# A change to a kernel

A Trainium2 kernel in raw Bass. Each change is traced through the code before it is run; then its result is given, and at the end why.

## The inputs

The reference program's inputs, by name, type and shape:

~~~text
x: float32 [64, 64, 128]
ctx_1024: float32 [64, 64, 128]
mask_SxS2_ik0: int32 [64, 64]
mask_Bx1x1xS2_if1: int32 [64, 1, 1, 64]
L0_xattn_sa_wq: float32 [128, 128]
L0_xattn_sa_bq: float32 [128]
L0_xattn_sa_wk: float32 [128, 128]
L0_xattn_sa_bk: float32 [128]
L0_xattn_sa_wv: float32 [128, 128]
L0_xattn_sa_bv: float32 [128]
L0_xattn_sa_wo: float32 [128, 128]
L0_xattn_sa_bo: float32 [128]
L0_xattn_ca_wq: float32 [128, 128]
L0_xattn_ca_bq: float32 [128]
L0_xattn_ca_wk: float32 [128, 128]
L0_xattn_ca_bk: float32 [128]
L0_xattn_ca_wv: float32 [128, 128]
L0_xattn_ca_bv: float32 [128]
L0_xattn_ca_wo: float32 [128, 128]
L0_xattn_ca_bo: float32 [128]
L0_xattn_ff_w1: float32 [128, 512]
L0_xattn_ff_b1: float32 [512]
L0_xattn_ff_w2: float32 [512, 128]
L0_xattn_ff_b2: float32 [128]
L0_xattn_g1: float32 [128]
L0_xattn_b1: float32 [128]
L0_xattn_g2: float32 [128]
L0_xattn_b2: float32 [128]
L0_xattn_g3: float32 [128]
L0_xattn_b3: float32 [128]
L0_ffn_ln1_g: float32 [128]
L0_ffn_ln1_b: float32 [128]
L0_ffn_ln2_g: float32 [128]
L0_ffn_ln2_b: float32 [128]
L0_ffn_mha_wq: float32 [2, 128, 16, 8]
L0_ffn_mha_bq: float32 [2, 16, 8]
L0_ffn_mha_wk: float32 [2, 128, 16, 8]
L0_ffn_mha_bk: float32 [2, 16, 8]
L0_ffn_mha_wv: float32 [2, 128, 16, 8]
L0_ffn_mha_bv: float32 [2, 16, 8]
L0_ffn_mha_wo: float32 [2, 16, 8, 128]
L0_ffn_mha_bo: float32 [2, 128]
L0_ffn_mha_rw: float32 [128, 2]
L0_ffn_mha_rb: float32 [2]
L0_ffn_ffn_rw: float32 [128, 8]
L0_ffn_ffn_rb: float32 [8]
L0_ffn_fw1: float32 [8, 128, 256]
L0_ffn_fw2: float32 [8, 256, 128]
~~~

## The kernel

This version passes the check below. Parts that the changes do not touch are left out, as marked.

~~~python
from contextlib import ExitStack
import concourse.bass as bass
from concourse import mybir
from concourse.alu_op_type import AluOpType as ALU
ACT = mybir.ActivationFunctionType
AX = mybir.AxisListType
F32 = mybir.dt.float32
BF16 = mybir.dt.bfloat16
I32 = mybir.dt.int32
P = 128
B, S, D = 64, 64, 128
H, DK = 16, 8
GB = 8
NS = 2
NIT = B // GB // NS
T = GB * S
NT = T // P
NPAIR = GB // 2
HALF = H // 2
NJJ = HALF // 2
VW = DK + 1
VB = H * VW
NFF = 512 // P
NE, NC = 8, 256 // P
NA = 4
MASKED = -(2.0 ** 30)
SCALE = float(DK) ** -0.5
ADD, SUB, MUL = ALU.add, ALU.subtract, ALU.mult
CORES = ((0, 0), (1, 0), (0, 1), (1, 1), (0, 2), (0, 3), (1, 2), (1, 3))
NP = NPAIR * len(CORES)
NSLOT = 3
POOL_CST = 8 + NS + 3 + 4 + 2 * 3 + 4 + 4 + 2 + 2
DVE_CST = 22
GAINS = (1, 2, 2, 3, 0, 0, 0)
HEAVY = ("stats", "norm", "v", "mix", "logits", "probs", "mean")
GENERAL = [f"G{i}" for i in range(7 - 2 * NSLOT)]
SLOT_BANKS = {f"X{i}": divmod(i, 2) for i in range(4)}
BANKS = GENERAL + list(SLOT_BANKS)
COPIES = {"turn": 1, "q": 1, "k": 2, "v": 4, "wo": 1, "mix": NT, "h": 1, "fo": 1, "logits": 1, "eh": 1, "eo": NT}
OUTSIDE = (1, 2, 3)
EPS = (1e-5,) * 5 + (1e-6,) * 2
class Signal:
    def __init__(self, sem, per_step, before):
        self.sem, self.per, self.before = sem, per_step, before
    def at(self, it, n):
        return it * self.per + (self.before + n)
def experts(s, of):
    units = [("eh", s, (of[0], c)) for c in range(NC)]
    for e in of:
        if e + 1 in of:
            units += [("eh", s, (e + 1, c)) for c in range(NC)]
        units.append(("eo", s, e))
    return units + [("fin", s, 0)] * (NE - 1 in of)
def schedule():
    order, banks = [], list(GENERAL)
    waiting = {"T": [], "N": []}
    def norm(s, k):
        return [("stats", s, k), None, None, ("norm", s, k)] + [("gain", s, (k, i)) for i in range(GAINS[k])]
    def kv(s, a):
        return [("k", s, a), ("v", s, a)]
    def start(s):
        return norm(s, 0) + [("turn", s, 0), ("q", s, 0), ("turn", s, 1)] + kv(s, 0)
    def after_self(s):
        return [("wo", s, 0)] + norm(s, 1) + [("turn", s, 2), ("q", s, 1)]
    def after_cross(s):
        return ([("wo", s, 1)] + norm(s, 2) + [("turn", s, 3)] + [("h", s, c) for c in range(NFF)] + [("fo", s, 0)]
                + norm(s, 3) + norm(s, 4) + norm(s, 5)
                + [("turn", s, 4), ("mean", s, 0), ("logits", s, 0), ("probs", s, 0)])
    def after_mixed(s):
        return [("mix", s, 1)] + norm(s, 6) + [("turn", s, 5), ("mean", s, 1), ("logits", s, 1), ("probs", s, 1)]
    def place(unit):
        bank = None
        if unit[0] in COPIES:
            bank = banks.pop(0)
            banks.append(bank)
        order.append((*unit, bank))
    def side(todo, heavy=True):
        if todo and todo[0] and todo[0][0] in HEAVY and not heavy:
            return
        unit = todo.pop(0) if todo else None
        if unit:
            place(unit)
            if todo and todo[0] and todo[0][0] == "gain" and unit[0] != "gain":
                place(todo.pop(0))
    def gap(chain, filler):
        assert not any(waiting.values())
        banks[:] = GENERAL + list(SLOT_BANKS)
        chain, filler = [u for u in chain if u], list(filler)
        total, n = len(filler), len(chain)
        while chain or filler:
            side(chain)
            while filler and (total - len(filler)) * n < (n - len(chain)) * total:
                side(filler)
        banks[:] = GENERAL
    def period(new, todo, late):
        t, n = (waiting[u].pop() if waiting[u] else None for u in ("T", "N"))
        if t is not None:
            order.append(("T", None, t, None))
        if n is not None:
            order.append(("N", None, n, None))
        side(todo)
        if new is not None:
            order.append(("S", 0, new, None))
        side(todo)
        if n is not None:
            order.append(("O", None, n, None))
        todo[:0] = late
        if t is not None:
            order.append(("H", None, t, None))
        if new is not None:
            order.append(("S", 1, new, None))
            waiting["T"].append(new)
        side(todo, heavy=False)
        if t is not None:
            order.append(("W", None, t, None))
            waiting["N"].append(t)
        side(todo, heavy=False)
    def core(k, early, late=()):
        todo = list(early)
        for i in range(NPAIR):
            period(NPAIR * k + i, todo, list(late) if i == 1 else [])
        return todo
    def flush(todo):
        while any(waiting.values()):
            period(None, todo, [])
    def rest(todo):
        for unit in todo:
            if unit:
                place(unit)
    first, last = experts(1, range(NE // 2)), experts(1, range(NE // 2, NE))
    gap(start(0), first)
    rest(core(0, start(1)))
    rest(core(1, kv(0, 1), after_self(0)))
    rest(core(2, kv(1, 1), after_self(1)))
    a = core(3, [], after_cross(0))
    flush(a)
    gap(a + [("q", 0, 2)] + kv(0, 2), last)
    place(("fetch", 0, 0))
    b = core(4, [("q", 0, 3)] + kv(0, 3), after_cross(1))
    rest(core(5, b + [("q", 1, 2)] + kv(1, 2), [("mix", 0, 0)]))
    a = core(6, [("q", 1, 3)] + kv(1, 3), after_mixed(0))
    a = core(7, a, [("mix", 1, 0)])
    flush(a)
    gap(a + after_mixed(1), experts(0, range(NE)))
    return order
class Banks:
    def __init__(self, order):
        self.of, self.filled, self.copied = {}, dict.fromkeys(BANKS, 0), dict.fromkeys(BANKS, 0)
        self.after = []
        for unit, s, arg, bank in order:
            if bank:
                self.of[unit, s, arg] = (bank, self.filled[bank], self.copied[bank])
                self.filled[bank] += 1
                self.copied[bank] += COPIES[unit]
            self.after.append(dict(self.copied))
        self.experts = [(s, arg) for unit, s, arg, _ in order if unit == "eo"]
def build(nc, x, ctx_in, mask_sa, mask_ca, w, out):
# ... lines 158 to 162 left out
    with ExitStack() as stack:
        def sb(name, shape, dt=F32):
            return stack.enter_context(nc.sbuf_tensor(name, shape, dt))
        def sbs(name, shape, dt=F32, n=NS):
            return [sb(f"{name}_{i}", shape, dt) for i in range(n)]
        def sem(name, per_step):
            s = Signal(stack.enter_context(nc.semaphore(name)), per_step, int(per_step > 0))
            if per_step:
                primed.append(s.sem)
            return s
        def sems(name, per_step):
            return [sem(f"{name}_{i}", per_step) for i in range(NS)]
# ... lines 175 to 180 left out
        spread = sb("spread", [64, 2, P], BF16)
# ... lines 182 to 184 left out
        wq = sb("wq", [P, NA, D])
        wk = sb("wk", [P, NA, D])
        wv = sb("wv", [P, NA, D])
        wo = sb("wo", [P, NA, D])
        bq = sb("bq", [P, NA])
        bk = sb("bk", [P, 2, NA])
        b_in = sb("b_in", [P, 2, NA])
        half_of = sb("half_of", [P, 2])
        by_8 = sb("by_8", [P, H])
        bv = sb("bv", [P, NA, D])
        bo = sb("bo", [P, NA, D])
        gcol = sb("gcol", [P, 4])
        bcol = sb("bcol", [P, 4])
        grow = sb("grow", [P, 3, D])
        brow = sb("brow", [P, 3, D])
        w1 = sb("w1", [P, NFF, P])
        b1 = sb("b1", [P, NFF])
        w2 = sb("w2", [P, NFF, D])
        b2 = sb("b2", [P, D])
# ... lines 204 to 233 left out
        qt = sbs("qt", [P, T])
        qd = sbs("qd", [P, HALF, T])
# ... lines 236 to 245 left out
        psS = [stack.enter_context(nc.psum_tensor(f"psS{i}", [P, 1024], F32)) for i in range(NSLOT)]
        psG = {b: stack.enter_context(nc.psum_tensor(f"ps{b}", [P, 512], F32)) for b in GENERAL}
        psT = stack.enter_context(nc.psum_tensor("psT", [P, 512], F32))
# ... lines 249 to 252 left out
        pool_cst, dve_cst, act_cst, pe_cst = sem("pool_cst", 0), sem("dve_cst", 0), sem("act_cst", 0), sem("pe_cst", 0)
# ... lines 254 to 257 left out
        stats, meanvar, hat = sems("stats", 7 * NT), sems("meanvar", 7 * NT), sems("hat", 7 * NT)
        pw = sems("pw", 4 * 2 + 3 * 3)
        PW = (0, 2, 5, 8, 11, 13, 15, 17)
        residual = sems("residual", 5)
        x1_steps, acc_init = sems("x1_steps", 3), sems("acc_init", 2 * NT)
        nsummed, nbcast = sems("nsummed", 2), sems("nbcast", 2)
        rt, rt_exp = sems("rt", 5 + 5 + 9), sems("rt_exp", 2)
        fin_ready = sems("fin_ready", 1)
        QD = 16 * HALF
        qd_in = sems("qd_in", QD * len(CORES) // 2)
        scored, turned, maxed = sem("scored", 2 * NP), sem("turned", 2 * NP), sem("maxed", NP)
        max_t, max_q, max_d = sem("max_t", NP), sem("max_q", 2 * NP), sem("max_d", NP)
        shifted, exped, pved = sem("shifted", NP), sem("exped", NP), sem("pved", NP)
        inverted, normed = sem("inverted", NP), sem("normed", 2 * NP)
        o_ps, o_sb = sem("o_ps", NP), sem("o_sb", 2 * NP)
        core_of = {c: k for k, c in enumerate(CORES)}
        def full(it, key):
            bank, f, _ = uses.of[key]
            return filled[bank].sem, filled[bank].at(it, f + 1)
        def out_of(it, key, n=None):
            bank, _, c = uses.of[key]
            return copied[bank].sem, copied[bank].at(it, c + (COPIES[key[0]] if n is None else n))
        def latest(keys, but=()):
            by_bank = {uses.of[key][0]: key for key in keys}
            return [key for b, key in by_bank.items() if b not in but]
        def done(it, signal, n):
            return signal.sem, signal.at(it, max(n, 0))
        def spread_in(it, k):
            return done(it, qd_in[k % 2], QD * (k // 2 + 1))
        block = stack.enter_context(nc.Block())
        tiles = "(t p) d -> p t d"
        def rep(ap, n):
            return ap.rearrange("(a n) -> a n", a=1).broadcast_to([P, n])
        def col(ap):
            return ap.rearrange("(p a) -> p a", a=1)
# ... lines 293 to 322 left out
        N_CST = 16 * len(loads)
# ... lines 324 to 328 left out
        def _(sp):
            nonlocal uses
            uses = step_uses
            def fetch(s, group):
                rows = bass.ts(group, T)
                sp.dma_start(xt[s][:, :, :], x_rows[rows, :].rearrange(tiles, p=P)).then_inc(x_in[s].sem, 16)
                sp.dma_start(ct[s][:, :, :], ctx_rows[rows, :].rearrange(tiles, p=P)).then_inc(ctx_ready[s].sem, 16)
            def fetch_mask(s, group):
                sp.dma_start(pm_int[:, :], pm_rows[:, bass.ts(group, T)].broadcast_to([P, T])).then_inc(pm_in[s].sem, 16)
            for s in primed:
                sp.sem_inc(s, 1)
            sp.dma_start(m_int[:, :], mask_sa).then_inc(mask_in.sem, 16)
            fetch(0, 0)
            fetch_mask(0, 0)
            for dst, src in loads:
                sp.dma_start(dst, src).then_inc(cst_in.sem, 16)
            def q(it, s, a):
                k = core_of[s, a]
                sp.wait_ge(*out_of(it, ("q", s, a)))
                sp.nop(nofuse=True)
                sp.wait_ge(*done(it, scored, 2 * NPAIR * (k - 1)))
                for j in range(HALF):
                    r = slice(2 * DK * j, 2 * DK * (j + 1))
                    sp.dma_start(qd[k % 2][r, j, :], qt[k % 2][r, :])\
                        .then_inc(qd_in[k % 2].sem, 16)
            def fin_(it, s, _):
                rows = bass.ts(NIT + it - 1 if s else it, T)
                sp.wait_ge(*done(it, fin_ready[s], 1))
                sp.nop(nofuse=True)
                sp.dma_start(out_rows[rows, :].rearrange(tiles, p=P), acc[s][:, :, :]).then_inc(stored[s].sem, 16)
            with sp.Fori(0, NIT) as it:
                sp.wait_ge(*done(it, x1_steps[1], 0))
                sp.nop(nofuse=True)
                fetch(1, NIT + it)
                sp.wait_ge(*done(it, pm_ready[0], 4))
                sp.nop(nofuse=True)
                fetch_mask(1, NIT + it)
                for unit, s, arg, _ in order:
                    if unit == "q":
                        q(it, s, arg)
                    if unit == "fin":
                        fin_(it, s, arg)
                    if unit == "fetch":
                        sp.wait_ge(*done(it, x1_steps[0], 3))
                        sp.nop(nofuse=True)
                        fetch(0, it + 1)
                        fetch_mask(0, it + 1)
            uses = end_uses
            for unit, s, arg, _ in end:
                if unit == "fin":
                    fin_(NIT, s, arg)
            for s in range(NS):
                sp.wait_ge(*done(NIT, stored[s], 16 * s))
        NO_GROUP = [ft[1][5], acc[1], x1[1], wsel[1]]
        @block.gpsimd
        def _(pool):
# ... lines 385 to 388 left out
            for t, value in fills:
                pool.memset(t[tuple(slice(None) for _ in t.shape)], value).then_inc(pool_cst.sem, 1)
            n = len(fills)
            pool.wait_ge(pool_cst.sem, n)
# ... lines 393 to 399 left out
            pool.affine_select(out=earlier[:, :, :], in_=earlier[:, :, :], compare_op=ALU.is_gt, fill=0.0, base=0,
                               pattern=[[1, NE], [-1, NE]], channel_multiplier=0).then_inc(pool_cst.sem, 1)
            pool.affine_select(out=spread[:, :, :].rearrange("p b (g k) -> p b g k", g=2),
                               in_=spread[:, :, :].rearrange("p b (g k) -> p b g k", g=2),
# ... lines 404 to 415 left out
                               compare_op=ALU.is_ge, fill=0.0, base=15,
                               pattern=[[16, 2], [32, 2], [0, S]], channel_multiplier=-1).then_inc(pool_cst.sem, 1)
            pool.affine_select(out=by_8[:, :], in_=by_8[:, :], compare_op=ALU.is_ge, fill=0.0, base=DK - 1,
                               pattern=[[DK, H]], channel_multiplier=-1).then_inc(pool_cst.sem, 1)
            pool.wait_ge(pool_cst.sem, n + 2)
            pool.wait_ge(cst_in.sem, N_CST)
            pool.tensor_tensor(out=bo[:, 1, :], in0=bo[:, 1, :], in1=brow[:, 0, :], op=ADD).then_inc(pool_cst.sem, 1)
            pool.tensor_tensor(out=b2[:, :], in0=b2[:, :], in1=brow[:, 1, :], op=ADD).then_inc(pool_cst.sem, 1)
            pool.wait_ge(pool_cst.sem, POOL_CST)
            def stats_(it, s, k):
                if k in OUTSIDE:
                    pool.wait_ge(*done(it, meanvar[s], NT * (k + 1)))
                    pool.tensor_tensor(out=rs[s][:, 1, :], in0=mv[s][:, :, 1], in1=half_pow[:, :], op=ALU.pow)\
                        .then_inc(pw[s].sem, 1)
                else:
                    pool.wait_ge(*done(it, pw[s], PW[k] + 1))
                    pool.tensor_tensor(out=rs[s][:, 0, :], in0=rs[s][:, 1, :], in1=mhalf_pow[:, :], op=ALU.pow)\
                        .then_inc(pw[s].sem, 1)
            def gain(it, s, step):
                k, i = step
                with_bias = (bo[:, 0, :], bo[:, 1, :], b2[:, :], brow[:, 2, :])[k]
                row = with_bias if i or not k else grow[:, k - 1, :]
                dst, signal, n = (x1[s], x1_steps[s], i) if k == 3 else (resid[s], residual[s], (0, 1, 3)[k] + i)
                if i == 0:
                    pool.wait_ge(*done(it, hat[s], NT * (k + 1)))
                else:
                    pool.wait_ge(*done(it, signal, n))
                pool.tensor_tensor(
                    out=dst[:, :, :], in0=dst[:, :, :] if i else hats[s][k][:, :, :],
                    in1=xt[s][:, :, :] if i == 2 else row.unsqueeze(1).broadcast_to([P, NT, D]),
                    op=MUL if k and i == 0 else ADD).then_inc(signal.sem, 1)
            def T_(it, _, n):
                pool.wait_ge(*done(it, max_q, 2 * n + 2))
                pool.wait_ge(*done(it, shifted, n - 1))
                pool.tensor_tensor(
                    out=dd[:, n % 2, :].rearrange("p (c q) -> p c q", q=32),
                    in0=heads_eq[:, :].unsqueeze(2).broadcast_to([64, 16, 32]),
                    in1=m2[:, n % 2, :].unsqueeze(1).broadcast_to([64, 16, 32]), op=MUL).then_inc(max_d.sem, 1)
            def fin_(it, s, _):
                pool.wait_ge(*out_of(it, ("eo", s, NE - 1)))
                pool.tensor_tensor(out=acc[s][:, :, :], in0=acc[s][:, :, :], in1=x1[s][:, :, :], op=ADD)\
                    .then_inc(fin_ready[s].sem, 1)
            mine = {"stats": stats_, "gain": gain, "T": T_, "fin": fin_}
            with pool.Fori(0, NIT) as it:
                for unit, s, arg, _ in order:
                    if unit in mine:
                        mine[unit](it, s, arg)
            uses = end_uses
            for unit, s, arg, _ in end:
                if unit in mine:
                    mine[unit](NIT, s, arg)
        @block.scalar
        def _(act):
# ... lines 469 to 472 left out
            act.activation(q_any[:, :].rearrange("p (b q) -> p b q", q=S),
                           psT[:, 0:S].unsqueeze(1).broadcast_to([P, GB, S]), ACT.Copy).then_inc(act_cst.sem, 1)
            act.wait_ge(pe_cst.sem, 4)
            act.activation(wo[:, :, :].rearrange("p a n -> p (a n)"), psG[:, :], ACT.Copy).then_inc(act_cst.sem, 1)
            act.wait_ge(dve_cst.sem, DVE_CST)
            def bank(key):
                b = uses.of[key][0]
                return bank_of[b], copied[b].sem
            def turn(it, s, i):
                src, sem_ = bank(("turn", s, i))
                act.wait_ge(*full(it, ("turn", s, i)))
                if i < 2:
                    act.activation(ft[s][i][:, :], src, ACT.Copy).then_inc(sem_, 1)
                else:
                    act.activation(ft[s][i][:, :], src, ACT.Identity, bias=bcol[:, i - 2:i - 1],
                                   scale=gcol[:, i - 2:i - 1]).then_inc(sem_, 1)
            def q(it, s, a):
                if a == 0:
                    return
                k = core_of[s, a]
                src, sem_ = bank(("q", s, a))
                act.wait_ge(*full(it, ("q", s, a)))
                act.wait_ge(*spread_in(it, k - 2))
                act.activation(qt[k % 2][:, :], src, ACT.Identity, bias=bq[:, a:a + 1]).then_inc(sem_, 1)
            def k_(it, s, a):
                if a == 1:
                    return
                k = core_of[s, a]
                src, sem_ = bank(("k", s, a))
                act.wait_ge(*full(it, ("k", s, a)))
                act.wait_ge(*done(it, scored, 2 * NPAIR * (k - 1)))
                for gg in range(2):
                    act.activation(kst[k % 2][:, :, gg, :], src.rearrange("p (b k) -> p b k", k=S), ACT.Identity,
                                   bias=bk[:, gg, a:a + 1], scale=half_of[:, gg:gg + 1]).then_inc(sem_, 1)
            def H_(it, _, n):
                act.wait_ge(*done(it, shifted, n + 1))
                act.wait_ge(*done(it, pved, n - 1))
                act.activation(pr[:, n % 2, :, :].rearrange("p b c -> p (b c)"), psS[n % NSLOT][:, :], ACT.Exp,
                               scale=SCALE).then_inc(exped.sem, 1)
            def O_(it, _, n):
                k, i = divmod(n, NPAIR)
                act.wait_ge(*done(it, o_ps, n + 1))
                if k >= 2:
                    s, a = CORES[k - 2]
                    act.wait_ge(*full(it, ("mix", s, a - 2) if a > 1 else ("wo", s, a)))
                for jj in range(2):
                    act.activation(o2[k % 2][64 * jj:64 * jj + 64, 2 * i:2 * i + 2, :],
                                   psT[0:64, 0:256].rearrange("p (b j q) -> p b j q", b=2, j=2)[:, :, jj, :],
                                   ACT.Copy).then_inc(o_sb.sem, 1)
            def h(it, s, c):
                src, sem_ = bank(("h", s, c))
                act.wait_ge(*full(it, ("h", s, c)))
                for key in latest([("fo", 0, 0)] if s else [], (uses.of["h", s, c][0],)):
                    act.wait_ge(*full(it, key))
                act.activation(ht[:, c, :], src, ACT.Relu, bias=b1[:, c:c + 1]).then_inc(sem_, 1)
            def mean(it, s, k):
                act.wait_ge(*done(it, nsummed[s], k + 1))
                act.activation(nbc[s][:, :, :], nsum[s][:, :].unsqueeze(2).broadcast_to([P, GB, S]), ACT.Copy,
                               scale=1.0 / S).then_inc(nbcast[s].sem, 1)
            def logits(it, s, k):
                ne = (2, NE)[k]
                act.wait_ge(*done(it, rt[s], 5 * k + 2))
                act.activation(ex_l[s][:, :, 0:ne], lg[s][:, :, 0:ne], ACT.Exp).then_inc(rt_exp[s].sem, 1)
# ... lines 536 to 558 left out
        def _(dve):
            nonlocal uses
            uses = step_uses
            dve.memset(ones_row[:, :], 1.0).then_inc(dve_cst.sem, 1)
            dve.wait_ge(pool_cst.sem, POOL_CST)
            for gg in range(2):
                dve.tensor_copy(eye_bf[:, gg, :], ident[0:S, 0:S]).then_inc(dve_cst.sem, 1)
            dve.tensor_copy(perm_q.rearrange("p (j g d) -> p g j d", g=2, d=DK),
                            ident[:, :].rearrange("p (g j d) -> p g j d", g=2, d=DK)).then_inc(dve_cst.sem, 1)
            for gg in range(2):
                dve.tensor_copy(
                    perm_o.rearrange("p (j t g d) -> p g t j d", j=2, t=NJJ, d=DK)[:, gg],
                    ident[:, :].rearrange("p (g t j d) -> p g t j d", g=2, t=NJJ, d=DK)[:, gg])\
                    .then_inc(dve_cst.sem, 1)
            dve.tensor_reduce(half_of[:, :], by_8[:, :].rearrange("p (j g) -> p g j", g=2), axis=AX.X, op=ADD)\
                .then_inc(dve_cst.sem, 1)
            dve.wait_ge(mask_in.sem, 16)
            dve.tensor_scalar(m_open[:, :], m_int[:, :], 0.0, None, ALU.not_equal).then_inc(dve_cst.sem, 1)
            dve.wait_ge(dve_cst.sem, 8)
            dve.tensor_reduce(q_open[:, :], m_open[:, :], axis=AX.X, op=ALU.max).then_inc(dve_cst.sem, 1)
            dve.wait_ge(dve_cst.sem, 9)
            dve.tensor_scalar(q_diag[:, :], ident[0:S, 0:S], q_open[:, 0:1], None, MUL).then_inc(dve_cst.sem, 1)
            dve.wait_ge(cst_in.sem, N_CST)
            for i, dst in enumerate((wq, wk)):
                for a in range(NA):
                    dve.tensor_copy(dst[:, a, :].rearrange("p (j g d) -> p g j d", g=2, d=DK),
                                    raw[:, i, a, :].rearrange("p (g j d) -> p g j d", g=2, d=DK))\
                        .then_inc(dve_cst.sem, 1)
            dve.wait_ge(pe_cst.sem, 1)
            dve.tensor_scalar(mask_t[:, :], psG[0:S, 0:S], 1.0, -MASKED, SUB, MUL).then_inc(dve_cst.sem, 1)
            dve.wait_ge(pe_cst.sem, 3)
            dve.tensor_copy(bq[:, :], psT[:, 0:NA]).then_inc(dve_cst.sem, 1)
            for gg in range(2):
                dve.tensor_scalar(bk[:, gg, :], psT[:, NA:2 * NA], half_of[:, gg:gg + 1], None, MUL)\
                    .then_inc(dve_cst.sem, 1)
            dve.wait_ge(act_cst.sem, 2)
            dve.wait_ge(dve_cst.sem, DVE_CST)
            def bank(key):
                b = uses.of[key][0]
                return bank_of[b], copied[b].sem
            def source(s, k):
                return (xt[s], res[s], res[s], res[s], x1[s], hats[s][4], acc[s])[k]
            def stats_(it, s, k):
                if k == 0:
                    dve.wait_ge(*done(it, x_in[s], 16))
                elif k < 3:
                    dve.wait_ge(*out_of(it, ("wo", s, k - 1)))
                elif k == 3:
                    dve.wait_ge(*out_of(it, ("fo", s, 0)))
                elif k == 4:
                    dve.wait_ge(*done(it, x1_steps[s], 3))
                elif k == 5:
                    dve.wait_ge(*done(it, hat[s], 5 * NT))
                else:
                    dve.wait_ge(*out_of(it, ("mix", s, 1)))
                for t in range(NT):
                    dve.bn_stats(st[s][:, t, :], source(s, k)[:, t, :]).then_inc(stats[s].sem, 1)
                dve.wait_ge(*done(it, stats[s], NT * (k + 1)))
                dve.nop(nofuse=True)
                for t in range(NT):
                    dve.bn_aggr(mv[s][:, t, :], st[s][:, t, :]).then_inc(meanvar[s].sem, 1)
                if k not in OUTSIDE:
                    dve.wait_ge(*done(it, meanvar[s], NT * (k + 1)))
                    dve.tensor_scalar(rs[s][:, 1, :], mv[s][:, :, 1], EPS[k], None, ADD).then_inc(pw[s].sem, 1)
            def norm_(it, s, k):
                if k in OUTSIDE:
                    dve.wait_ge(*done(it, pw[s], PW[k] + 1))
                    dve.tensor_scalar(rs[s][:, 1, :], rs[s][:, 1, :], EPS[k], None, ADD).then_inc(pw[s].sem, 1)
                    dve.wait_ge(*done(it, pw[s], PW[k] + 2))
                    dve.reciprocal(rs[s][:, 0, :], rs[s][:, 1, :]).then_inc(pw[s].sem, 1)
# ... lines 629 to 632 left out
                if k == 0:
# ... lines 634 to 637 left out
                    for gg in range(2):
                        dve.tensor_scalar(pm_bias[s][:, :, gg, :], pm_int[0:1, :].rearrange("p (b k) -> p b k", k=S),
                                          0.0, MASKED, ALU.is_equal, MUL).then_inc(pm_ready[s].sem, 1)
            def q(it, s, a):
                if a:
                    return
                k = core_of[s, 0]
                src, sem_ = bank(("q", s, 0))
                dve.wait_ge(*full(it, ("q", s, 0)))
                dve.wait_ge(*spread_in(it, k - 2))
                dve.scalar_tensor_tensor(out=qt[k % 2][:, :], in0=src, scalar=bq[:, 0:1], in1=q_any[:, :], op0=ADD,
                                         op1=MUL).then_inc(sem_, 1)
            def k_(it, s, a):
                if a != 1:
                    return
                k = core_of[s, 1]
                src, sem_ = bank(("k", s, 1))
                dve.wait_ge(*full(it, ("k", s, 1)))
                dve.wait_ge(*done(it, scored, 2 * NPAIR * (k - 1)))
                for gg in range(2):
                    dve.scalar_tensor_tensor(
                        out=kst[k % 2][:, :, gg, :], in0=src.rearrange("p (b k) -> p b k", k=S),
                        scalar=bk[:, gg, 1:2], in1=pm[s][:, gg, :].rearrange("p (b k) -> p b k", k=S), op0=ADD,
                        op1=MUL).then_inc(sem_, 1)
            def v(it, s, a):
                k = core_of[s, a]
                src_, sem_ = bank(("v", s, a))
                dve.wait_ge(*full(it, ("v", s, a)))
                dve.wait_ge(*done(it, pved, NPAIR * (k - 2)))
                for c in range(2):
                    for gg in range(2):
# ... lines 669 to 671 left out
                        dve.tensor_tensor(out=vb[k % 3][64 * gg:64 * gg + 64, c:GB:2, gg, :, 0:DK],
                                          in0=src[:, :, gg, :, :],
                                          in1=bias.unsqueeze(1).broadcast_to([64, NT, HALF, DK]), op=ADD)\
                            .then_inc(sem_, 1)
            def S_(it, c, n):
                dve.wait_ge(*done(it, scored, 2 * n + c + 1))
                if c == 0:
                    dve.wait_ge(*done(it, maxed, n))
                dve.transpose(tr[:, 512 * c:512 * c + 512], psS[n % NSLOT][:, 512 * c:512 * c + 512])\
                    .then_inc(turned.sem, 1)
                if c == 1:
                    dve.wait_ge(*done(it, turned, 2 * n + 2))
                    dve.wait_ge(*done(it, max_t, n - 1))
                    dve.tensor_reduce(rmax[:, n % 2, :], tr[:, :].rearrange("p (c k) -> p c k", k=32), axis=AX.X,
                                      op=ALU.max).then_inc(maxed.sem, 1)
            def T_(it, _, n):
                dve.wait_ge(*done(it, max_t, n + 1))
                dve.wait_ge(*done(it, max_d, n - 1))
                for gg in range(2):
                    src = psT[0:32, 256 + 64 * gg:320 + 64 * gg].rearrange("p (k q) -> p q k", k=2)
                    dve.tensor_reduce(m2[32 * gg:32 * gg + 32, n % 2, :], src, axis=AX.X, op=ALU.max)\
                        .then_inc(max_q.sem, 1)
            def N_(it, _, n):
                o = psS[n % NSLOT][:, 0:2 * VB].rearrange("p (c j v) -> p c j v", j=2, v=VW)
                dve.wait_ge(*done(it, pved, n + 1))
                dve.reciprocal(rd[:, n % 2, :], o[:, :, :, DK]).then_inc(inverted.sem, 1)
                dve.wait_ge(*done(it, inverted, n + 1))
                dve.wait_ge(*done(it, o_ps, n - 1))
                for jj in range(2):
                    r = slice(64 * jj, 64 * jj + 64)
                    dve.tensor_tensor(
                        out=on[r, n % 2, :, :].rearrange("p b (c d) -> p (b c) d", d=DK), in0=o[r, :, jj, 0:DK],
                        in1=rd[r, n % 2, :].rearrange("p (c j) -> p c j", j=2)[:, :, jj].unsqueeze(2)
                        .broadcast_to([64, 16, DK]), op=MUL).then_inc(normed.sem, 1)
            def wo_(it, s, a):
                src, sem_ = bank(("wo", s, a))
                dve.wait_ge(*full(it, ("wo", s, a)))
                dve.wait_ge(*done(it, residual[s], 2 * a + 1))
                dve.tensor_tensor(out=res[s][:, :, :], in0=src.rearrange("p (t d) -> p t d", d=D),
                                  in1=resid[s][:, :, :], op=ADD).then_inc(sem_, 1)
            def fo(it, s, _):
                src, sem_ = bank(("fo", s, 0))
                dve.wait_ge(*full(it, ("fo", s, 0)))
                dve.wait_ge(*done(it, residual[s], 5))
                dve.tensor_tensor(out=res[s][:, :, :], in0=src.rearrange("p (t d) -> p t d", d=D),
                                  in1=resid[s][:, :, :], op=ADD).then_inc(sem_, 1)
            def mix(it, s, m):
                src, sem_ = bank(("mix", s, m))
                dve.wait_ge(*full(it, ("mix", s, m)))
                if m:
                    dve.wait_ge(*out_of(it, ("mix", s, 0)))
                else:
                    dve.wait_ge(*done(it, acc_init[s], 2 * NT))
                for t in range(NT):
                    dve.scalar_tensor_tensor(out=acc[s][:, t, :], in0=src[:, P * t:P * t + P],
                                             scalar=p1[s][:, t, m:m + 1], in1=acc[s][:, t, :], op0=MUL, op1=ADD)\
                        .then_inc(sem_, 1)
            def mean(it, s, k):
                dve.wait_ge(*out_of(it, ("turn", s, 4 + k)))
                dve.tensor_reduce(nsum[s][:, :], ft[s][4 + k][:, :].rearrange("p (b s) -> p b s", s=S), axis=AX.X,
                                  op=ADD).then_inc(nsummed[s].sem, 1)
            def logits(it, s, k):
                ne, rb, n = (2, NE)[k], (rb1, rb2)[k], 5 * k
# ... lines 735 to 744 left out
            def probs(it, s, k):
# ... lines 746 to 778 left out
                dve.wait_ge(*done(it, rt[s], n + 4))
                dve.tensor_reduce(l, beats[:, :, :, :], axis=AX.X, op=ADD).then_inc(rt[s].sem, 1)
                dve.wait_ge(*done(it, rt[s], n + 5))
                dve.scalar_tensor_tensor(out=ws, in0=l, scalar=2.0, in1=p, op0=ALU.is_lt, op1=MUL)\
                    .then_inc(rt[s].sem, 1)
                dve.wait_ge(*done(it, rt[s], n + 6))
                dve.tensor_reduce(m, ws, axis=AX.X, op=ADD).then_inc(rt[s].sem, 1)
                dve.wait_ge(*done(it, rt[s], n + 7))
                dve.reciprocal(m, m).then_inc(rt[s].sem, 1)
# ... lines 788 to 791 left out
            def eo(it, s, e):
                src, sem_ = bank(("eo", s, e))
                dve.wait_ge(*full(it, ("eo", s, e)))
                if e:
                    dve.wait_ge(*out_of(it, ("eo", s, e - 1)))
                for t in range(NT):
                    dve.scalar_tensor_tensor(out=acc[s][:, t, :], in0=src[:, P * t:P * t + P],
                                             scalar=wsel[s][:, t, e:e + 1], in1=acc[s][:, t, :], op0=MUL, op1=ADD)\
                        .then_inc(sem_, 1)
            mine = {"stats": stats_, "norm": norm_, "q": q, "k": k_, "v": v, "S": S_, "T": T_, "N": N_, "wo": wo_,
                    "fo": fo, "mix": mix, "mean": mean, "logits": logits, "probs": probs, "eo": eo}
            with dve.Fori(0, NIT) as it:
                for unit, s, arg, _ in order:
                    if unit in mine:
                        mine[unit](it, s, arg)
            uses = end_uses
            for unit, s, arg, _ in end:
                if unit in mine:
                    mine[unit](NIT, s, arg)
        @block.tensor
        def _(pe):
            nonlocal uses
            uses = step_uses
            pe.wait_ge(dve_cst.sem, 10)
            pe.wait_ge(pool_cst.sem, POOL_CST)
            pe.transpose(psG[0:S, 0:S], m_open[:, :], ident[0:S, 0:S]).then_inc(pe_cst.sem, 1)
            pe.matmul(psT[:, 0:S], ones[0:S, :], q_diag[:, :], start=True, stop=True).then_inc(pe_cst.sem, 1)
            pe.wait_ge(cst_in.sem, N_CST)
            pe.wait_ge(act_cst.sem, 1)
            pe.matmul(psT[:, 0:2 * NA], perm_q, b_in[:, :, :].rearrange("p i a -> p (i a)"), start=True, stop=True)\
                .then_inc(pe_cst.sem, 1)
            pe.wait_ge(dve_cst.sem, 19)
            pe.matmul(psG[:, :], perm_o, raw[:, 2, :, :].rearrange("p a n -> p (a n)"), start=True, stop=True)\
                .then_inc(pe_cst.sem, 1)
            pe.wait_ge(act_cst.sem, 2)
            pe.wait_ge(dve_cst.sem, DVE_CST)
            pairs = [0]
            def bank(it, key, *inputs):
                b, _, c = uses.of[key]
                pe.wait_ge(*done(it, copied[b], c))
                for other in latest(inputs, (b,)):
                    pe.wait_ge(*out_of(it, other))
                if b in SLOT_BANKS:
                    pe.wait_ge(*done(it, normed, 2 * pairs[0]))
                return bank_of[b], filled[b].sem
            def turn(it, s, i):
                src = (hats[s][0], ct[s], hats[s][1], hats[s][2], hats[s][5], hats[s][6])[i]
                dst, sem_ = bank(it, ("turn", s, i))
                if i == 1:
                    pe.wait_ge(*done(it, ctx_ready[s], 16))
                else:
                    pe.wait_ge(*done(it, hat[s], NT * (1, 0, 2, 3, 6, 7)[i]))
                for t in range(NT):
                    last = pe.transpose(dst[:, P * t:P * t + P], src[:, t, :], ident[:, :])
                last.then_inc(sem_, 1)
            def q(it, s, a):
                i = (0, 2, 4, 4)[a]
                dst, sem_ = bank(it, ("q", s, a), ("turn", s, i))
                pe.matmul(dst, wq[:, a, :], ft[s][i][:, :], start=True, stop=True).then_inc(sem_, 1)
            def k_(it, s, a):
                i = (0, 1, 4, 4)[a]
                dst, sem_ = bank(it, ("k", s, a), ("turn", s, i))
                pe.matmul(dst, wk[:, a, :], ft[s][i][:, :], start=True, stop=True).then_inc(sem_, 1)
            def v(it, s, a):
                i = (0, 1, 4, 4)[a]
                dst, sem_ = bank(it, ("v", s, a), ("turn", s, i))
                for t in range(NT):
                    last = pe.matmul(dst[:, P * t:P * t + P], ft[s][i][:, P * t:P * t + P], wv[:, a, :],
                                     start=True, stop=True)
                last.then_inc(sem_, 1)
            def S_(it, c, n, at):
                k, i = divmod(n, NPAIR)
                s, a = CORES[k]
                pairs[0] = n + 1
                if c == 0:
                    shared = [b for b, (slot, _) in SLOT_BANKS.items() if slot == n % NSLOT]
                    if i == 0:
                        pe.wait_ge(*spread_in(it, k))
                        for key in latest([("k", s, a)], shared):
                            pe.wait_ge(*out_of(it, key))
                        if a == 1:
                            pe.wait_ge(*done(it, pm_ready[s], 4))
                    for b in shared:
                        pe.wait_ge(*done(it, copied[b], at.get(b, 0)))
                    pe.wait_ge(*done(it, normed, 2 * (n - NSLOT + 1)))
                b = 2 * i + c
                dst = psS[n % NSLOT][:, 512 * c:512 * c + 512]
# ... lines 879 to 883 left out
                if a == 1:
                    last = pe.matmul(dst, pm_bias[s][:, b, :, :].rearrange("p g k -> p (g k)"), ones_row[:, :],
                                     start=False, stop=True)
                last.then_inc(scored.sem, 1)
            def T_(it, _, n, outputs):
                pe.wait_ge(*done(it, maxed, n + 1))
                pe.wait_ge(*done(it, o_sb, 2 * outputs))
                pe.wait_ge(*done(it, max_q, 2 * n))
                pe.transpose(psT[0:32, 256:384], rmax[:, n % 2, :], ident[:, :]).then_inc(max_t.sem, 1)
            def H_(it, _, n):
                pe.wait_ge(*done(it, max_d, n + 1))
                for c in range(2):
                    last = pe.matmul(psS[n % NSLOT][:, 512 * c:512 * c + 512], spread[:, c, :], dd[:, n % 2, :],
                                     start=False, stop=True, skip_group_check=True)
                last.then_inc(shifted.sem, 1)
            def W_(it, _, n):
                k, i = divmod(n, NPAIR)
                s, a = CORES[k]
                if i == 0:
                    pe.wait_ge(*out_of(it, ("v", s, a)))
                pe.wait_ge(*done(it, exped, n + 1))
                for c in range(2):
                    for t in range(NJJ):
                        last = pe.matmul(psS[n % NSLOT][:, VB * c + 36 * t:VB * c + 36 * t + 36],
                                         pr[:, n % 2, c, P * t:P * t + P],
                                         vb[k % 3][:, 2 * i + c, :, 2 * t:2 * t + 2, :]
                                         .rearrange("p g j v -> p g (j v)"), start=True, stop=True)
                last.then_inc(pved.sem, 1)
            def O_(it, _, n, maxima):
                pe.wait_ge(*done(it, normed, 2 * n + 2))
                pe.wait_ge(*done(it, max_q, 2 * maxima))
                pe.wait_ge(*done(it, o_sb, 2 * n))
                pe.nop(nofuse=True)
                for c in range(2):
                    last = pe.transpose(psT[0:64, P * c:P * c + P], on[:, n % 2, c, :], ident[:, :])
                last.then_inc(o_ps.sem, 1)
            def project(it, key, a):
                s = key[1]
                k = core_of[s, a]
                dst, sem_ = bank(it, key)
                pe.wait_ge(*done(it, o_sb, 2 * NPAIR * (k + 1)))
                for t in range(NT):
                    last = pe.matmul(dst[:, P * t:P * t + P], o2[k % 2][:, 2 * t:2 * t + 2, :]
                                     .rearrange("p b q -> p (b q)"), wo[:, a, :], start=True, stop=True)
                last.then_inc(sem_, 1)
            def wo_(it, s, a):
                project(it, ("wo", s, a), a)
            def mix(it, s, m):
                project(it, ("mix", s, m), 2 + m)
            def h(it, s, c):
                dst, sem_ = bank(it, ("h", s, c), ("turn", s, 3))
                pe.matmul(dst, w1[:, c, :], ft[s][3][:, :], start=True, stop=True).then_inc(sem_, 1)
            def fo(it, s, _):
                dst, sem_ = bank(it, ("fo", s, 0), *(("h", s, c) for c in range(NFF)))
                for t in range(NT):
                    for c in range(NFF):
                        last = pe.matmul(dst[:, P * t:P * t + P], ht[:, c, P * t:P * t + P], w2[:, c, :],
                                         start=c == 0, stop=c == NFF - 1)
                last.then_inc(sem_, 1)
            def logits(it, s, k):
                ne, rw = (2, NE)[k], (rw1, rw2)[k]
                dst, sem_ = bank(it, ("logits", s, k))
                pe.wait_ge(*done(it, nbcast[s], k + 1))
                for t in range(NT):
                    last = pe.matmul(dst[:, ne * t:ne * t + ne], nbc[s][:, 2 * t:2 * t + 2, :]
                                     .rearrange("p b s -> p (b s)"), rw[:, :], start=True, stop=True)
                last.then_inc(sem_, 1)
            def eh(it, s, ec):
                e, c = ec
                key = ("eh", s, ec)
                dst, sem_ = bank(it, key) if s else bank(it, key, ("turn", s, 5))
                b = step_uses.of["turn", s, 5][0]
                if s and b != uses.of[key][0]:
                    pe.wait_ge(*done(it, copied[b], 0))
                pe.matmul(dst, e1[:, e, c, :], ft[s][5][:, :], start=True, stop=True).then_inc(sem_, 1)
            def eo(it, s, e):
                dst, sem_ = bank(it, ("eo", s, e), *(("eh", s, (e, c)) for c in range(NC)))
                for t in range(NT):
                    for c in range(NC):
                        last = pe.matmul(dst[:, P * t:P * t + P], eht[:, e % 2, c, P * t:P * t + P], e2[:, e, c, :],
                                         start=c == 0, stop=c == NC - 1)
                last.then_inc(sem_, 1)
# ... lines 966 to 984 left out
def kernel(**inputs):
# ... lines 986 to 990 left out
    for name, value in inputs.items():
        a = np.ascontiguousarray(value)
        arrays[f"in_{name}"] = a
        ap[name] = nc.dram_tensor(f"in_{name}", a.shape, mybir.dt.from_np(a.dtype), kind="ExternalInput").ap()
    out = nc.dram_tensor("out_0", (B, S, D), F32, kind="ExternalOutput").ap()
# ... lines 996 to 1012 left out
~~~

## The check

Each version is built for the chip and then run in the instruction-level simulator with its race detector on. The run must end, and the outputs must be finite and agree with the reference within bounds. A version can fail by a data race, a semaphore race, a deadlock, NaN or inf, wrong values, a read of memory that it has not written, or a refusal by the build. The simulator fills memory that was never written with NaN and refuses most reads of bytes that still belong to an earlier tile.

## Change 1, to the kernel above

~~~diff
--- before.py
+++ after.py
@@ -1,4 +1,5 @@
 from contextlib import ExitStack
+from itertools import zip_longest
 import concourse.bass as bass
 from concourse import mybir
 from concourse.alu_op_type import AluOpType as ALU
@@ -30,7 +31,7 @@
 NP = NPAIR * len(CORES)
 NSLOT = 3
 POOL_CST = 8 + NS + 3 + 4 + 2 * 3 + 4 + 4 + 2 + 2
-DVE_CST = 22
+DVE_CST = 23
 GAINS = (1, 2, 2, 3, 0, 0, 0)
 HEAVY = ("stats", "norm", "v", "mix", "logits", "probs", "mean")
 GENERAL = [f"G{i}" for i in range(7 - 2 * NSLOT)]
@@ -39,6 +40,7 @@
 COPIES = {"turn": 1, "q": 1, "k": 2, "v": 4, "wo": 1, "mix": NT, "h": 1, "fo": 1, "logits": 1, "eh": 1, "eo": NT}
 OUTSIDE = (1, 2, 3)
 EPS = (1e-5,) * 5 + (1e-6,) * 2
+NFLUSH = 5
 class Signal:
     def __init__(self, sem, per_step, before):
         self.sem, self.per, self.before = sem, per_step, before
@@ -61,9 +63,9 @@
     def start(s):
         return norm(s, 0) + [("turn", s, 0), ("q", s, 0), ("turn", s, 1)] + kv(s, 0)
     def after_self(s):
-        return [("wo", s, 0)] + norm(s, 1) + [("turn", s, 2), ("q", s, 1)]
+        return [("wo", s, 0)] + norm(s, 1) + [("turn", s, 2), ("q", s, 1), ("spread", s, 1)]
     def after_cross(s):
-        return ([("wo", s, 1)] + norm(s, 2) + [("turn", s, 3)] + [("h", s, c) for c in range(NFF)] + [("fo", s, 0)]
+        return ([("wo", s, 1)] + norm(s, 2) + [("turn", s, 3)] + [("h", s, c) for c in range(NFF)] + [None, ("fo", s, 0)]
                 + norm(s, 3) + norm(s, 4) + norm(s, 5)
                 + [("turn", s, 4), ("mean", s, 0), ("logits", s, 0), ("probs", s, 0)])
     def after_mixed(s):
@@ -120,28 +122,35 @@
         for i in range(NPAIR):
             period(NPAIR * k + i, todo, list(late) if i == 1 else [])
         return todo
-    def flush(todo):
+    def flush(todo, late=()):
         while any(waiting.values()):
-            period(None, todo, [])
+            period(None, todo, late)
+            late = ()
     def rest(todo):
         for unit in todo:
             if unit:
                 place(unit)
+    def together(*lists):
+        return [u for step in zip_longest(*lists) for u in step if u]
     first, last = experts(1, range(NE // 2)), experts(1, range(NE // 2, NE))
     gap(start(0), first)
     rest(core(0, start(1)))
     rest(core(1, kv(0, 1), after_self(0)))
     rest(core(2, kv(1, 1), after_self(1)))
     a = core(3, [], after_cross(0))
-    flush(a)
-    gap(a + [("q", 0, 2)] + kv(0, 2), last)
+    flush(a, last[:NFLUSH])
+    b = after_cross(1)
+    ahead = b.index(("norm", 1, 3))
+    gap(a + [("q", 0, 2)] + kv(0, 2), together(last[NFLUSH:], b[:ahead]))
     place(("fetch", 0, 0))
-    b = core(4, [("q", 0, 3)] + kv(0, 3), after_cross(1))
+    b = core(4, [("q", 0, 3)] + kv(0, 3) + b[ahead:])
     rest(core(5, b + [("q", 1, 2)] + kv(1, 2), [("mix", 0, 0)]))
     a = core(6, [("q", 1, 3)] + kv(1, 3), after_mixed(0))
     a = core(7, a, [("mix", 1, 0)])
-    flush(a)
-    gap(a + after_mixed(1), experts(0, range(NE)))
+    rest(a)
+    e = experts(0, range(NE))
+    flush([], e[:NFLUSH])
+    gap(after_mixed(1), e[NFLUSH:])
     return order
 class Banks:
     def __init__(self, order):
@@ -191,6 +200,7 @@
         b_in = sb("b_in", [P, 2, NA])
         half_of = sb("half_of", [P, 2])
         by_8 = sb("by_8", [P, H])
+        col_of = sb("col_of", [P, HALF])
         bv = sb("bv", [P, NA, D])
         bo = sb("bo", [P, NA, D])
         gcol = sb("gcol", [P, 4])
@@ -264,6 +274,7 @@
         rt, rt_exp = sems("rt", 5 + 5 + 9), sems("rt_exp", 2)
         fin_ready = sems("fin_ready", 1)
         QD = 16 * HALF
+        qd_first, qd_second = sem("qd_first", 2), sem("qd_second", 2)
         qd_in = sems("qd_in", QD * len(CORES) // 2)
         scored, turned, maxed = sem("scored", 2 * NP), sem("turned", 2 * NP), sem("maxed", NP)
         max_t, max_q, max_d = sem("max_t", NP), sem("max_q", 2 * NP), sem("max_d", NP)
@@ -349,7 +360,8 @@
                 sp.wait_ge(*done(it, scored, 2 * NPAIR * (k - 1)))
                 for j in range(HALF):
                     r = slice(2 * DK * j, 2 * DK * (j + 1))
-                    sp.dma_start(qd[k % 2][r, j, :], qt[k % 2][r, :])\
+                    c = slice(2 * P if a == 1 else 0, T)
+                    sp.dma_start(qd[k % 2][r, j, c], qt[k % 2][r, c])\
                         .then_inc(qd_in[k % 2].sem, 16)
             def fin_(it, s, _):
                 rows = bass.ts(NIT + it - 1 if s else it, T)
@@ -422,6 +434,7 @@
             pool.tensor_tensor(out=bo[:, 1, :], in0=bo[:, 1, :], in1=brow[:, 0, :], op=ADD).then_inc(pool_cst.sem, 1)
             pool.tensor_tensor(out=b2[:, :], in0=b2[:, :], in1=brow[:, 1, :], op=ADD).then_inc(pool_cst.sem, 1)
             pool.wait_ge(pool_cst.sem, POOL_CST)
+            pool.wait_ge(dve_cst.sem, 9)
             def stats_(it, s, k):
                 if k in OUTSIDE:
                     pool.wait_ge(*done(it, meanvar[s], NT * (k + 1)))
@@ -444,6 +457,13 @@
                     out=dst[:, :, :], in0=dst[:, :, :] if i else hats[s][k][:, :, :],
                     in1=xt[s][:, :, :] if i == 2 else row.unsqueeze(1).broadcast_to([P, NT, D]),
                     op=MUL if k and i == 0 else ADD).then_inc(signal.sem, 1)
+            def spread_(it, s, a):
+                k, c = core_of[s, a], slice(P, 2 * P)
+                pool.wait_ge(*out_of(it, ("q", s, a)))
+                pool.wait_ge(*done(it, scored, 2 * NPAIR * (k - 1)))
+                pool.tensor_tensor(out=qd[k % 2][:, :, c], in0=qt[k % 2][:, c].unsqueeze(1).broadcast_to([P, HALF, P]),
+                                 in1=col_of[:, :].unsqueeze(2).broadcast_to([P, HALF, P]), op=MUL)\
+                    .then_inc(qd_second.sem, 1)
             def T_(it, _, n):
                 pool.wait_ge(*done(it, max_q, 2 * n + 2))
                 pool.wait_ge(*done(it, shifted, n - 1))
@@ -455,7 +475,7 @@
                 pool.wait_ge(*out_of(it, ("eo", s, NE - 1)))
                 pool.tensor_tensor(out=acc[s][:, :, :], in0=acc[s][:, :, :], in1=x1[s][:, :, :], op=ADD)\
                     .then_inc(fin_ready[s].sem, 1)
-            mine = {"stats": stats_, "gain": gain, "T": T_, "fin": fin_}
+            mine = {"stats": stats_, "gain": gain, "spread": spread_, "T": T_, "fin": fin_}
             with pool.Fori(0, NIT) as it:
                 for unit, s, arg, _ in order:
                     if unit in mine:
@@ -572,11 +592,13 @@
                     .then_inc(dve_cst.sem, 1)
             dve.tensor_reduce(half_of[:, :], by_8[:, :].rearrange("p (j g) -> p g j", g=2), axis=AX.X, op=ADD)\
                 .then_inc(dve_cst.sem, 1)
+            dve.tensor_reduce(col_of[:, :], by_8[:, :].rearrange("p (j g) -> p j g", g=2), axis=AX.X, op=ADD)\
+                .then_inc(dve_cst.sem, 1)
             dve.wait_ge(mask_in.sem, 16)
             dve.tensor_scalar(m_open[:, :], m_int[:, :], 0.0, None, ALU.not_equal).then_inc(dve_cst.sem, 1)
-            dve.wait_ge(dve_cst.sem, 8)
+            dve.wait_ge(dve_cst.sem, 9)
             dve.tensor_reduce(q_open[:, :], m_open[:, :], axis=AX.X, op=ALU.max).then_inc(dve_cst.sem, 1)
-            dve.wait_ge(dve_cst.sem, 9)
+            dve.wait_ge(dve_cst.sem, 10)
             dve.tensor_scalar(q_diag[:, :], ident[0:S, 0:S], q_open[:, 0:1], None, MUL).then_inc(dve_cst.sem, 1)
             dve.wait_ge(cst_in.sem, N_CST)
             for i, dst in enumerate((wq, wk)):
@@ -684,6 +706,13 @@
                     dve.wait_ge(*done(it, max_t, n - 1))
                     dve.tensor_reduce(rmax[:, n % 2, :], tr[:, :].rearrange("p (c k) -> p c k", k=32), axis=AX.X,
                                       op=ALU.max).then_inc(maxed.sem, 1)
+            def spread_(it, s, a):
+                k, c = core_of[s, a], slice(0, P)
+                dve.wait_ge(*out_of(it, ("q", s, a)))
+                dve.wait_ge(*done(it, scored, 2 * NPAIR * (k - 1)))
+                dve.tensor_tensor(out=qd[k % 2][:, :, c], in0=qt[k % 2][:, c].unsqueeze(1).broadcast_to([P, HALF, P]),
+                                 in1=col_of[:, :].unsqueeze(2).broadcast_to([P, HALF, P]), op=MUL)\
+                    .then_inc(qd_first.sem, 1)
             def T_(it, _, n):
                 dve.wait_ge(*done(it, max_t, n + 1))
                 dve.wait_ge(*done(it, max_d, n - 1))
@@ -798,7 +827,7 @@
                     dve.scalar_tensor_tensor(out=acc[s][:, t, :], in0=src[:, P * t:P * t + P],
                                              scalar=wsel[s][:, t, e:e + 1], in1=acc[s][:, t, :], op0=MUL, op1=ADD)\
                         .then_inc(sem_, 1)
-            mine = {"stats": stats_, "norm": norm_, "q": q, "k": k_, "v": v, "S": S_, "T": T_, "N": N_, "wo": wo_,
+            mine = {"stats": stats_, "norm": norm_, "spread": spread_, "q": q, "k": k_, "v": v, "S": S_, "T": T_, "N": N_, "wo": wo_,
                     "fo": fo, "mix": mix, "mean": mean, "logits": logits, "probs": probs, "eo": eo}
             with dve.Fori(0, NIT) as it:
                 for unit, s, arg, _ in order:
@@ -812,7 +841,7 @@
         def _(pe):
             nonlocal uses
             uses = step_uses
-            pe.wait_ge(dve_cst.sem, 10)
+            pe.wait_ge(dve_cst.sem, 11)
             pe.wait_ge(pool_cst.sem, POOL_CST)
             pe.transpose(psG[0:S, 0:S], m_open[:, :], ident[0:S, 0:S]).then_inc(pe_cst.sem, 1)
             pe.matmul(psT[:, 0:S], ones[0:S, :], q_diag[:, :], start=True, stop=True).then_inc(pe_cst.sem, 1)
@@ -820,7 +849,7 @@
             pe.wait_ge(act_cst.sem, 1)
             pe.matmul(psT[:, 0:2 * NA], perm_q, b_in[:, :, :].rearrange("p i a -> p (i a)"), start=True, stop=True)\
                 .then_inc(pe_cst.sem, 1)
-            pe.wait_ge(dve_cst.sem, 19)
+            pe.wait_ge(dve_cst.sem, 20)
             pe.matmul(psG[:, :], perm_o, raw[:, 2, :, :].rearrange("p a n -> p (a n)"), start=True, stop=True)\
                 .then_inc(pe_cst.sem, 1)
             pe.wait_ge(act_cst.sem, 2)
@@ -865,8 +894,12 @@
                 pairs[0] = n + 1
                 if c == 0:
                     shared = [b for b, (slot, _) in SLOT_BANKS.items() if slot == n % NSLOT]
+                    if i < 2 and a == 1:
+                        signal, before = (qd_first, qd_second)[i], [x for _, x in CORES[:k]].count(1)
+                        pe.wait_ge(*done(it, signal, before + 1))
+                    elif i == (2 if a == 1 else 0):
+                        pe.wait_ge(*spread_in(it, k))
                     if i == 0:
-                        pe.wait_ge(*spread_in(it, k))
                         for key in latest([("k", s, a)], shared):
                             pe.wait_ge(*out_of(it, key))
                         if a == 1:
~~~

### Trace

**1. Hunks in order, no judgement.**
- `DVE_CST` 22→23; `NFLUSH = 5`; `zip_longest` imported.
- `after_self` gains unit `("spread", s, 1)`; `after_cross` gains a `None` before `fo`.
- `flush` takes `late`; `together` interleaves two lists.
- Order: `last[:5]` goes in the first flush, the head of `after_cross(1)` in the middle gap, `rest(a)` before the second flush, which takes `e[:5]`.
- New SBUF tensor `col_of` [128, 8]; new semaphores `qd_first`, `qd_second`, 2 per iteration.
- The SP DMA for a == 1 covers only columns 256..511 of `qd`.
- Pool: a wait for `dve_cst` 9, and `spread_` on columns 128..255. DVE: the `col_of` reduce, `spread_` on columns 0..127.
- Constant waits 8→9, 9→10, 10→11, 19→20.
- PE `S_`: new waits by pair for a == 1.

**2. Constant counts.** DVE increments: `ones_row` 1, `eye_bf` 3, `perm_q` 4, `perm_o` 6, `half_of` 7, `col_of` 8, `m_open` 9. The wait for 9 precedes `q_open` (10), the wait for 10 precedes `q_diag` (11), and PE waits for 11. `wq`/`wk` reach 19, `mask_t` 20, and PE waits for 20 before overwriting `psG`. `bq` 21, `bk` 23 = `DVE_CST`. Pool's wait for 9 comes after its own `POOL_CST`, on which DVE depends, so no cycle arises.

**3. Values of `col_of`.** `by_8[p, h]` marks the head h whose 8 rows contain p. Summing g in `"p (j g) -> p j g"` leaves 1 for 16j ≤ p < 16j+16. That is the DMA slice `2*DK*j : 2*DK*(j+1)`. The product puts `qt` in those rows and zero elsewhere. DVE reads `col_of` after `DVE_CST`; Pool after 9. Values match the old DMA.

**4. Columns against pairs.** T = 512 with 8 batches of 64; pair i owns batches 2i and 2i+1, so columns 128i..128i+127. DVE fills pair 0, Pool pair 1, the DMAs pairs 2 and 3. PE waits `qd_first` at i=0, `qd_second` at i=1, `spread_in` at i=2. The score matmul itself (lines 879-883) is left out; its batch index `b = 2 * i + c` is printed. Eight DMAs of 16 still make QD = 128, and only the full total is awaited, which is what the Trainium skill's DMA page demands of a completion count.

**5. Values of the new semaphores.** a == 1 occurs at k=2 and k=3. At it=0 the primed base is 1: PE waits for 2 at k=2 and 3 at k=3; at it=1, 4 and 5. DVE alone increments `qd_first` and Pool alone `qd_second`, in the order s=0, s=1. No other increment after the prime can meet a wait.

**6. Can `qt` be overwritten under DVE or Pool?** The ACT `q` for k=4 waits only `spread_in(it, 2)`, which no longer covers the new readers. It also waits `full(it, ("q", 0, 2))`. That matmul stands in PE's stream after `S_` of core 2, which waited both semaphores at i=0 and i=1. MATMULs start and complete in program order by the Trainium skill's TensorE page, so the fill implies both reads ended. k=5 follows likewise: `q(0,3)` is placed in core 4, after core 3's `S_`.

**7. Can `qd` be overwritten early, or two writers meet?** `spread_` for k=2 waits `scored` 8: core 0 is fully scored, hence its DMAs landed. For k=3 it waits 16. Core 4's DMAs wait 24, so PE has passed all three waits of core 2. Within one core the three column ranges are disjoint. The scored waits guard every reuse.

**8. Does the spread precede its core on each engine?** `after_self(0)` is late in core 1 and `rest` places any remainder before core 2; `after_self(1)` likewise before core 3. Pool and DVE wait for the `q` copy, an earlier unit in the same order, and for older scores. PE's waits refer to earlier units. No loop forms.

**9. First flush by hand.** From `after_cross(0)`: period i=1 of core 3 places wo; i=2 places stats2 and two `None`; i=3 norm2 with gain, gain, turn3, h0. Flush period 1: h1, h2, then the late list enters and eh(4,0), eh(4,1) go. Period 2: eh(5,0), eh(5,1), eo4, h3. All five late units are placed. All use G0, and `bank` waits for each copy count in it, which also covers the inputs that `latest` excludes for eo4.

**10. Does `ht`, shared between s, break now that h(1,c) sits in the gap?** The remainder of `a` starts `None, fo`; `gap` strips `None` and calls `side(chain)` before any filler. So fo(0,0) precedes h(1,0) in PE's stream. ACT's h for s=1 waits `full` of h(1,c), and of fo(0,0) unless both share a bank; PE order covers that case. The next iteration's h(0) follows fo(1) the same way.

**11. Gap filler dependences.** `together` gives eh60, wo(1,1), eh61, stats(1,2), eo5, norm2, … fin, …, h3, fo(1,0), stats(1,3). wo(1,1) waits `o_sb` 32: the O of pair 15 is in flush period 2, earlier. Its residual wait, 3, is met by gains of k=1 placed before core 3. fo(1,0) waits residual 5, after the two gains of k=2. `x1[1]`, read by Pool's fin, is rewritten only by gains of k=3, in `b[ahead:]`, after the gap; the first of them waits for `hat`, which DVE raises after its wait for the `pw` increment that Pool makes behind fin. Whether `ft[1][3]` or `hats` alias live expert buffers is decided by declarations left out.

**12. Core 4 onward.** q, k, v of (0,3) lead core 4's list, so they precede core 5. turn(1,4) lies in `b[ahead:]` and its remainder heads core 5's list, before q(1,2). O of core 5 waits wo(1,1), now even earlier.

**13. Second flush.** `rest(a)` places the mixed units, including probs(0,1), before the flush. Period 1 places eh(0,0), eh(0,1); period 2 eh(1,0), eh(1,1), eo0; the literal `[]` therefore loses nothing. Is `wsel[0]` ready for eo0? The final probs write is left out, but DVE runs N of pair 31 after it, PE's O waits `normed` 64 from that, and eo0 is issued on PE after that O; DVE's `full` for eo0 follows. mix(1,1) comes in the gap after O of pair 31. `gap` finds `waiting` empty.

**14. Operand legality.** Both `tensor_tensor` calls take SBUF fp32 inputs starting at partition 0, three dims, no PSUM; the DVE inputs share a quadrant. Growth is 32 bytes per partition.

**15. Weighing.** No fault stands in the printed lines. The riskiest new access is the DVE and Pool read of `qt` before its rewrite; `pe.wait_ge(*done(it, signal, before + 1))` together with ACT's `full` wait closes it. The forecast is a pass, with residual risk in buffers whose declarations are left out.

Verdict before the run: it passes the check (chance of passing: 84 in 100).

### Result

The version passed the check.

## Why change 1 passed

A near version deadlocked:

~~~text
DeadlockException: Deadlock detected!
simulate(): machine quiescent with 6 timeline(s) still parked — deadlock:
  Core 0: DVE waits for PE, PE waits for SP, SP waits for ACT, ACT waits for DVE.
  The program has branches, so an instruction said to be still to come may never run.
  Core 0: DVE is stuck at I-2578 (EventSemaphore, just before kernel.py:702): scored (Sem154) is 41 and must be >= 42. PE I-3417 (Matmult, kernel.py:915) adds 1 on each pass of its loop, and PE is stuck in that loop at I-4414; 63 more instructions would add to it.
[cut]
~~~

From that version to this one:

~~~diff
--- before.py
+++ after.py
@@ -144,5 +144,5 @@
     gap(a + [("q", 0, 2)] + kv(0, 2), together(last[NFLUSH:], b[:ahead]))
     place(("fetch", 0, 0))
-    b = core(4, b[ahead:] + [("q", 0, 3)] + kv(0, 3))
+    b = core(4, [("q", 0, 3)] + kv(0, 3) + b[ahead:])
     rest(core(5, b + [("q", 1, 2)] + kv(1, 2), [("mix", 0, 0)]))
     a = core(6, [("q", 1, 3)] + kv(1, 3), after_mixed(0))
~~~

The rule comes from the code: each engine runs its units in the order `schedule()` built, so a core's q and k must stand before that core's first `S_` on PE, and its v before its first `W_`. Core 5 is `CORES[5] = (0, 3)`. `core(4, [("q", 0, 3)] + kv(0, 3) + b[ahead:])` keeps this: q and k go into period 0 of core 4, v into period 1.

The near version put the 16 entries of `b[ahead:]` first. Core 4's side slots, four to a period of which two refuse HEAVY units, get no further than turn(1,4). mean, logits, probs, q(0,3), k and v fall to core 5, where only mean precedes the first `S_`. PE then waits at `spread_in(it, 5)` for SP. SP waits for the ACT copy of q(0,3), whose matmul is still to come on PE.

The message fits: `scored` 41 is the prime of 1 plus 40 for pairs 0 to 19, and 42 is the first half of pair 20, core 5's first. ACT's wait for DVE is likely logits(1,0), placed after that `S_` and waiting on `rt`. That DVE work stands behind the parked DVE wait.

The trace in hindsight. The forecast was right. Step 12 decided it: "q, k, v of (0,3) lead core 4's list, so they precede core 5" is the ordering that the near version lost.

Step 11 is false in "eo5, norm2": `together` puts eh(7,0) and eh(7,1) between them, so the order is eo5, eh70, eh71, norm2. Its wait values 32, 3 and 5 recount correctly.

Step 13 is false in "`rest(a)` places the mixed units": the slots of cores 6 and 7 place them all, probs(0,1) in period 1 of core 7, so `rest(a)` gets an empty list. They still stand before the flush, so the step's conclusion holds.

Steps 3, 4, 11 and 13 met left-out lines: the fills of `by_8`, the score matmul, possible aliasing, and the last write of probs. The pass settles these for the check only. A chip was not run.

To carry over. When work lists merged into a software-pipelined schedule are reordered, count the slots of each period, blocked ones included, and check that the next core's q, k and v are placed before its first score matmul.
